# A change to a kernel

A Trainium2 kernel in Tile for eight cores. Each change is traced through the code before it is run; then its result is given, and at the end why.

## The inputs

From the reference program:

~~~python
kernel_name = 'mk_rec_standalone_d1_rec_r8_242de6'
_drawn_inputs = setup_float32
def setup_float32(seed: int=0):
    np.random.seed(seed)
    _w = jnp.asarray
    def _rec_inputs():
        import jax
        import jax.numpy as jnp
        _rk = jax.random.key(0)
        r_x = -0.000718957 + 1.00057 * jax.random.normal(jax.random.fold_in(_rk, 1), (512, 40, 32), jnp.float32)
        return r_x
    r_x = _rec_inputs()
    def _L0_rec_setup():
        import jax, jax.numpy as jnp
        import numpy as np
        B, F0, D = (256, 40, 32)
        LAYER0, LAYER1 = (128, 128)
        key = jax.random.key(0)
        k1, k2, k3 = jax.random.split(key, 3)
        x = jax.random.normal(k1, (B, F0, D), dtype=jnp.float32)
        W0 = jax.random.normal(k2, (F0, F0, LAYER0), dtype=jnp.float32) * 0.05
        b0 = jnp.zeros((LAYER0,), dtype=jnp.float32)
        W1 = jax.random.normal(k3, (F0, LAYER0 // 2, LAYER1), dtype=jnp.float32) * 0.05
        b1 = jnp.zeros((LAYER1,), dtype=jnp.float32)
        return {'x': x, 'W0': W0, 'b0': b0, 'W1': W1, 'b1': b1}
    _L0_rec_all = _L0_rec_setup()
    _L0_rec_in = {k: v for k, v in _L0_rec_all.items() if k in ('W0', 'b0', 'W1', 'b1')}
    del _L0_rec_all
    return {'r_x': r_x, 'L0_rec_W0': _L0_rec_in['W0'], 'L0_rec_b0': _L0_rec_in['b0'], 'L0_rec_W1': _L0_rec_in['W1'], 'L0_rec_b1': _L0_rec_in['b1']}
def setup_float32(seed=0):
    import zlib
    import numpy as np
    out = dict(_drawn_inputs(seed))
    spreads = {'L0_rec_b0': (0.0, 0.312), 'L0_rec_b1': (0.0, 0.1)}
    factors = {}
    for name, (base, spread) in spreads.items():
        noise = np.random.default_rng([zlib.crc32(name.encode()), seed]).standard_normal(out[name].shape)
        drawn = base * np.exp(spread * noise) if base else spread * noise
        out[name] = jnp.asarray(drawn.astype(out[name].dtype))
    for name, factor in factors.items():
        out[name] = (out[name] * factor).astype(out[name].dtype)
    return out
def setup_inputs():
    return {k: jnp.asarray(v).astype(jnp.bfloat16) for k, v in setup_float32(0).items()}
~~~

## The kernel

This version passes the check below.

~~~python
from contextlib import ExitStack
import numpy as np
import ml_dtypes
from concourse import bass, mybir
BF = mybir.dt.bfloat16
F32 = mybir.dt.float32
ACTF = mybir.ActivationFunctionType
ALU = mybir.AluOpType
AX = mybir.AxisListType
F, D, R = 40, 32, 128
NB = 64
CHUNKS = [8, 16, 16, 16, 8]
STARTS = [0, 8, 24, 40, 56]
NT = 7
KR = 120
GD = (1, 8, 15)
GN = (7, 7, 6)
def input_shard_spec():
    return {"r_x": (("core_a", "core_b", "hbm"), None, None)}
def _pairs():
    rows = {}
    for g in range(3):
        for t in range(GN[g]):
            for p in range(39):
                rows[t, 40 * g + p] = divmod(41 * p + GD[g] + t, 40)
    for i in range(F):
        rows[6, 80 + i] = (i, i)
    assert len({frozenset(r) for r in rows.values()}) == 820
    return rows
def _consts():
    sel = np.zeros((104, 4, 128), np.float32)
    cd = np.zeros((128, NT, 56), np.float32)
    for (t, p), (i, j) in _pairs().items():
        base = 64 * (t % 2)
        sel[base + i, t // 2, p] = 1.0
        sel[base + j, t // 2, p] = 1.0
        if i == j:
            cd[p, t, 16 + i] = 2.0
        else:
            cd[p, t, 16 + i] = -1.0
            cd[p, t, 16 + j] = -1.0
    for p in range(64, 80):
        cd[p, 6, p - 64] = 1.0
    selh = np.zeros((128, 4, 128), np.float32)
    for p in range(128):
        for J in range(4):
            selh[4 * (p % 16) + J, J, p] = 1.0
    ident = np.eye(128, dtype=np.float32)
    bf = ml_dtypes.bfloat16
    return (sel.astype(bf).reshape(104, -1),
            np.concatenate([cd.reshape(128, -1), selh.reshape(128, -1), ident], 1).astype(bf))
def _ap(t, offset, dims):
    return bass.AP(tensor=t.tensor, offset=t.offset + offset, ap=[list(d) for d in dims])
def kernel(tc, ins, outs):
    nc = tc.nc
    x, w0, b0, w1, b1 = (ins[k][:] for k in ("r_x", "L0_rec_W0", "L0_rec_b0", "L0_rec_W1", "L0_rec_b1"))
    w0_rows = w0.rearrange("i j s -> (i j) s")
    out = outs[0][:, :].rearrange("(r p) f -> p r f", r=8)
    c_sel, c_rest = _consts()
    d_sel = nc.inline_tensor(c_sel, name="c_sel")
    d_rest = nc.inline_tensor(c_rest, name="c_rest")
    NC = len(CHUNKS)
    ncol = [nb * D for nb in CHUNKS]
    colsl = [slice(s * D, (s + nb) * D) for s, nb in zip(STARTS, CHUNKS)]
    bsl = [slice(s, s + nb) for s, nb in zip(STARTS, CHUNKS)]
    rw = lambda r: r * R
    LO = 1386
    SCR = 2360 - LO
    with (
        tc.sbuf_pool(name="const", bufs=1) as cp,
        tc.sbuf_pool(name="work", bufs=2) as wp,
        tc.tile_pool(name="scr", bufs=1, space=bass.MemoryType.DRAM) as dp,
        tc.psum_pool(name="ps_a", bufs=2) as pa,
        tc.psum_pool(name="ps_b", bufs=1) as pb,
        tc.psum_pool(name="ps_c", bufs=2) as pc,
        ExitStack() as late,
    ):
        xd = [dp.tile([F, n], BF, name=f"xd{c}") for c, n in enumerate(ncol)]
        hd = [dp.tile([64, n], BF, name=f"hd{c}") for c, n in enumerate(ncol)]
        wd = dp.tile([SCR, R], BF, name="wd")
        sel = cp.tile([104, 4, 128], BF, name="sel")
        rest = cp.tile([128, NT * 56 + 512 + 128], BF, name="rest")
        cd = rest[:, 0:NT * 56].rearrange("p (t m) -> p t m", t=NT)
        selh = rest[:, NT * 56:NT * 56 + 512].rearrange("p (j m) -> p j m", j=4)
        ident = rest[:, NT * 56 + 512:]
        xt = [cp.tile([104, n], BF, name=f"xt{c}") for c, n in enumerate((256, 512, 1280))]
        wn = cp.tile([KR, NT, 128], BF, name="wn")
        wt = cp.tile([KR, NT, 128], BF, name="wt")
        v = cp.tile([KR, NT, 128], BF, name="v")
        w1s = [cp.tile([128, 4, 128], BF, name=f"w1s{i}") for i in range(5)]
        bias_b = cp.tile([128, 2], BF, name="bias_b")
        bias = cp.tile([128, 2], F32, name="bias")
        xa = [cp.tile([128, 5, n], BF, name=f"xa{c}") for c, n in enumerate(ncol)]
        ysum0 = cp.tile([128, NB], BF, name="ysum0")
        ysum1 = cp.tile([128, NB], BF, name="ysum1")
        junk = cp.tile([128, 512], BF, name="junk")
        def xcols(c):
            return (xt[c], slice(0, ncol[c])) if c < 2 else (xt[2], slice(colsl[c].start - 768, colsl[c].stop - 768))
        late.enter_context(tc.manual_schedule())
        def load_x(e, t, b_lo, nb, part):
            e.dma_start(out=xt[t][part:part + F, :].rearrange("p (b d) -> p b d", d=D),
                        in_=_ap(x, b_lo * F * D, [[D, F], [F * D, nb], [1, D]]))
        def load_xd(e, c):
            e.dma_start(out=xd[c][:].rearrange("i (b d) -> i b d", d=D),
                        in_=_ap(x, STARTS[c] * F * D, [[D, F], [F * D, CHUNKS[c]], [1, D]]))
        def load_xa(e, c):
            e.dma_start(out=xa[c][:].rearrange("p i n -> p (i n)"),
                        in_=xd[c][:].rearrange("(a i) n -> a (i n)", i=5)[:, None, :].to_broadcast([8, 16, 5 * ncol[c]]))
        def upper(e, g):
            e.dma_start(out=wn[40 * g:40 * g + 39, 0:GN[g], :].rearrange("p t s -> p (t s)"),
                        in_=_ap(w0, rw(GD[g]), [[rw(41), 39], [1, rw(GN[g])]]))
        def lower(e, g):
            n = 40 - GD[g] - GN[g] + 1
            e.dma_start(out=wt[40 * g:40 * g + n, 0:GN[g], :],
                        in_=_ap(w0, rw(40 * GD[g]), [[rw(41), n], [rw(40), GN[g]], [1, R]]))
        def lower_wrapped(e, g):
            n = 40 - GD[g] - GN[g] + 1
            e.dma_start(out=wt[40 * g + n:40 * g + 39, 0:GN[g], :],
                        in_=_ap(wd[:], rw(40 * GD[g] + 41 * n - LO), [[rw(41), 39 - n], [rw(40), GN[g]], [1, R]]))
        def load_w1(e, i):
            e.dma_start(out=w1s[i][:].rearrange("p j s -> p (j s)"),
                        in_=_ap(w1, rw(64 * i), [[rw(320), 8], [rw(4), 16], [1, 4 * R]]))
        sp_, ac, po = nc.sync, nc.scalar, nc.gpsimd
        nc.vector.memset(wn[:], 0.0)
        nc.vector.memset(wt[:], 0.0)
        nc.vector.memset(junk[:], 0.0)
        sp_.dma_start(out=wd[1599 - LO:SCR, :], in_=w0_rows[0:SCR - 1599 + LO, :])
        ac.dma_start(out=wd[0:1599 - LO, :], in_=w0_rows[LO:1599, :])
        load_x(sp_, 0, 0, 8, 0)
        ac.dma_start(out=sel[:].rearrange("p t m -> p (t m)"), in_=d_sel[:, :])
        load_x(sp_, 0, 0, 8, 64)
        ac.dma_start(out=rest[:], in_=d_rest[:, :])
        upper(po, 0)
        upper(po, 1)
        upper(po, 2)
        po.dma_start(out=wn[80:120, 6, :], in_=_ap(w0, 0, [[rw(41), 40], [1, R]]))
        lower(sp_, 0)
        lower(po, 1)
        lower(po, 2)
        lower_wrapped(sp_, 0)
        lower_wrapped(sp_, 1)
        lower_wrapped(sp_, 2)
        load_xd(po, 0)
        load_x(sp_, 1, 8, 16, 0)
        load_x(sp_, 1, 8, 16, 64)
        with nc.allow_non_contiguous_dma(reason="biases"):
            po.dma_start(out=bias_b[:, 0:1], in_=_ap(b0, 0, [[1, 128], [1, 1]]))
        load_xa(sp_, 0)
        load_w1(po, 0)
        load_w1(sp_, 1)
        load_xd(po, 1)
        load_w1(sp_, 2)
        load_w1(po, 3)
        load_w1(sp_, 4)
        load_xd(po, 2)
        load_xa(sp_, 1)
        with nc.allow_non_contiguous_dma(reason="biases"):
            po.dma_start(out=bias_b[:, 1:2], in_=_ap(b1, 0, [[1, 128], [1, 1]]))
        load_x(sp_, 2, 24, 40, 0)
        load_x(sp_, 2, 24, 40, 64)
        load_xd(po, 3)
        load_xd(po, 4)
        for c in (2, 3, 4):
            load_xa(po, c)
        z, r0, h0, h1, hr, sps = {}, {}, {}, {}, {}, {}
        def sums(c, half_):
            if half_ == 0:
                z[c] = wp.tile([128, NT, ncol[c]], BF, name="z")
            xs, cs = xcols(c)
            for t in range(4 * half_, min(4 * half_ + 4, NT)):
                if t % 2 == 0:
                    sps[c, t // 2] = pa.tile([128, 2, 512], F32, name="sp", tag="sp")
                base = 64 * (t % 2)
                nc.tensor.matmul(sps[c, t // 2][:, t % 2, :ncol[c]], lhsT=sel[base:base + F, t // 2, :],
                                 rhs=xs[base:base + F, cs], start=True, stop=True)
        def squares(c, k):
            m = min(2, NT - 2 * k)
            nc.scalar.activation(z[c][:, 2 * k:2 * k + m, :], sps[c, k][:, 0:m, :ncol[c]], ACTF.Square)
        def layer0(c):
            h0[c] = pb.tile([128, 512], F32, name="h0", tag="h0")
            for t in range(NT):
                nc.tensor.matmul(h0[c][:, :ncol[c]], lhsT=v[:, t, :], rhs=z[c][0:KR, t, :], start=t == 0, stop=t == NT - 1)
        def relu0(c):
            r0[c] = wp.tile([128, ncol[c]], BF, name="r0")
            nc.scalar.activation(r0[c][:], h0[c][:, :ncol[c]], ACTF.Relu, bias=bias[:, 0:1], scale=0.5)
        def spread_mm(c):
            hr[c] = wp.tile([128, 4, ncol[c]], BF, name="hr", bufs=3)
            for k in range(2):
                if ncol[c] == 256:
                    sps[c, "h", k] = pc.tile([128, 2, 256], F32, name="sph", tag="h1")
                else:
                    sps[c, "h", k] = pa.tile([128, 2, 512], F32, name="sp", tag="sp")
                for q in range(2):
                    nc.tensor.matmul(sps[c, "h", k][:, q, :ncol[c]], lhsT=selh[0:64, 2 * k + q, :], rhs=r0[c][0:64, :], start=True, stop=True)
        def spread_cp(c, k, e):
            (e.copy if e is nc.scalar else e.tensor_copy)(hr[c][:, 2 * k:2 * k + 2, :], sps[c, "h", k][:, :, :ncol[c]])
        def spread_dma(c):
            hr[c] = wp.tile([128, 4, ncol[c]], BF, name="hr", bufs=3)
            nc.sync.dma_start(out=hd[c][:], in_=r0[c][0:64, :])
            nc.sync.dma_start(out=hr[c][:].rearrange("p j n -> p (j n)"),
                              in_=hd[c][:].rearrange("(b j) n -> b (j n)", j=4)[None, :, :].to_broadcast([8, 16, 4 * ncol[c]]))
        def reduce_d(dst, src):
            with nc.allow_low_precision("sums are accumulated in fp32 and rounded once"):
                nc.vector.tensor_reduce(dst, src.rearrange("p (b d) -> p b d", d=D), axis=AX.X, op=ALU.add)
        def red0(c):
            reduce_d(ysum0[64:128, bsl[c]], r0[c][64:128, :])
        def layer1(c, i):
            if i == 0:
                h1[c] = pc.tile([128, 512], F32, name="h1", tag="h1")
            n = ncol[c]
            z1 = wp.tile([128, 4, n], BF, name="z1", bufs=6)
            nc.vector.tensor_mul(z1[:], hr[c][:], xa[c][:, i, None, :].to_broadcast([128, 4, n]))
            for J in range(4):
                nc.tensor.matmul(h1[c][:, :n], lhsT=w1s[i][:, J, :], rhs=z1[:, J, :], start=(i, J) == (0, 0), stop=(i, J) == (4, 3))
        def relu1(c):
            r0[c, 1] = wp.tile([128, ncol[c]], BF, name="r1")
            nc.scalar.activation(r0[c, 1][:], h1[c][:, :ncol[c]], ACTF.Relu, bias=bias[:, 1:2])
        def red1(c):
            reduce_d(ysum1[:, bsl[c]], r0[c, 1][:])
        def send(lo, hi, k):
            n = hi - lo
            yp = pb.tile([n, 192], F32, name="yp", tag="misc")
            nc.tensor.matmul(yp[:, 0:64], lhsT=ysum0[64:128, lo:hi], rhs=ident[64:128, 64:128], start=True, stop=True)
            nc.tensor.matmul(yp[:, 64:192], lhsT=ysum1[:, lo:hi], rhs=ident[:, :], start=True, stop=True)
            nc.vector.tensor_copy(mine[k][:], yp[:])
            cc.remote_dma_broadcast_einops(every[k][:], mine[k][:], remote_sem=cc.sems[k], repeat="R p f -> S p R f")
        def store(lo, hi, k):
            cc.wait_inc(cc.sems[k], 16, acquire=[every[k][:]])
            nc.sync.dma_start(out=out[lo:hi], in_=every[k][:])
        warm = pb.tile([128, 512], F32, name="warm", tag="h0")
        def keep_warm(k):
            for _ in range(k):
                nc.tensor.matmul(warm[:], lhsT=junk[:, 0:128], rhs=junk[:], start=True, stop=True)
        keep_warm(6)
        dps = pb.tile([128, 128], F32, name="dps", tag="misc")
        nc.scalar.activation(junk[:, 0:1], junk[:, 1:2], ACTF.Square)
        sums(0, 0)
        squares(0, 0)
        squares(0, 1)
        keep_warm(2)
        sums(0, 1)
        keep_warm(2)
        squares(0, 2)
        squares(0, 3)
        sums(1, 0)
        squares(1, 0)
        squares(1, 1)
        nc.vector.tensor_copy(bias[:, 0:1], bias_b[:, 0:1])
        nc.vector.tensor_add(v[:], wn[:], wt[:])
        for t in range(NT):
            nc.tensor.matmul(dps[64:120, :], lhsT=cd[0:KR, t, :], rhs=v[:, t, :], start=t == 0, stop=t == NT - 1)
        nc.vector.tensor_copy(v[64:120, 6, :], dps[64:120, :])
        layer0(0)
        relu0(0)
        sums(1, 1)
        squares(1, 2)
        spread_mm(0)
        spread_cp(0, 0, nc.vector)
        spread_cp(0, 1, nc.scalar)
        squares(1, 3)
        layer0(1)
        relu0(1)
        for c in range(NC):
            if c == 2:
                every = [cp.tile([56, 8, 192], BF, name="every0"), cp.tile([8, 8, 192], BF, name="every1")]
                mine = [cp.tile([56, 192], BF, name="mine0"), cp.tile([8, 192], BF, name="mine1")]
                cc = late.enter_context(tc.collective(
                    replica_groups=[list(range(8))], shared_outs=[e[:] for e in every], sems=2))
            ahead = c + 2 < NC
            if ahead and c:
                sums(c + 2, 0)
                squares(c + 2, 0)
                squares(c + 2, 1)
            layer1(c, 0)
            if c:
                red1(c - 1)
            layer1(c, 1)
            if c == 0:
                spread_mm(1)
                spread_cp(1, 1, nc.scalar)
            elif ahead:
                sums(c + 2, 1)
                squares(c + 2, 2)
                squares(c + 2, 3)
            layer1(c, 2)
            if c == 0:
                red0(0)
            if c == NC - 1:
                send(0, 56, 0)
            layer1(c, 3)
            if c + 1 < NC:
                red0(c + 1)
            layer1(c, 4)
            if c == 0:
                spread_cp(1, 0, nc.vector)
                nc.vector.tensor_copy(bias[:, 1:2], bias_b[:, 1:2])
                relu1(0)
                sums(2, 0)
                squares(2, 0)
                squares(2, 1)
                sums(2, 1)
                squares(2, 2)
                squares(2, 3)
            if 0 < c < NC - 1:
                relu1(c)
            if ahead:
                layer0(c + 2)
                relu0(c + 2)
                spread_dma(c + 2)
            if c == NC - 1:
                store(0, 56, 0)
        relu1(NC - 1)
        red1(NC - 1)
        send(56, 64, 1)
        store(56, 64, 1)
~~~

## The check

Each version is built for the chip and then run in the instruction-level simulator with its race detector on. The run must end, and the outputs must be finite and agree with the reference within bounds. A version can fail by a data race, a semaphore race, a deadlock, NaN or inf, wrong values, a read of memory that it has not written, or a refusal by the build. The simulator fills memory that was never written with NaN and refuses most reads of bytes that still belong to an earlier tile. Tile gives a tile its slot at its first write; tiles of one tag take their slots in the order in which the code first writes them, while other ready work may be reordered; a deadlock over slots is found when the kernel is built. The race detector takes semaphore waits and drains, with what follows from them, as order. Queue order serves between TensorE's matmuls and transposes, except in the row-tile case below; on another engine it does not order a compute instruction's write after an earlier compute instruction's read, whatever the distance. It also counts as data races, when nothing orders them, two engines on one PSUM bank and 32-partition quadrant, reads included; two matmuls from different row tiles of one tiling mode into one bank and quadrant; and two Pool instructions in which different Q7 cores both read or both write the same 16 partitions, the cores being counted from each operand's start partition. A wait on an engine's compute instruction covers its earlier compute instructions. Most reads of SBUF or PSUM bytes last written under another tensor's name are refused, padding included.

## Change 1, to the kernel above

~~~diff
--- before.py
+++ after.py
@@ -9,8 +9,9 @@
 AX = mybir.AxisListType
 F, D, R = 40, 32, 128
 NB = 64
-CHUNKS = [8, 16, 16, 16, 8]
-STARTS = [0, 8, 24, 40, 56]
+CHUNKS = [8, 8, 16, 16, 8, 8]
+STARTS = [sum(CHUNKS[:c]) for c in range(len(CHUNKS))]
+BY_PE = 3
 NT = 7
 KR = 120
 GD = (1, 8, 15)
@@ -41,14 +42,15 @@
             cd[p, t, 16 + j] = -1.0
     for p in range(64, 80):
         cd[p, 6, p - 64] = 1.0
-    selh = np.zeros((128, 4, 128), np.float32)
+    selh = np.zeros((64, 4, 128), np.float32)
     for p in range(128):
         for J in range(4):
             selh[4 * (p % 16) + J, J, p] = 1.0
     ident = np.eye(128, dtype=np.float32)
     bf = ml_dtypes.bfloat16
     return (sel.astype(bf).reshape(104, -1),
-            np.concatenate([cd.reshape(128, -1), selh.reshape(128, -1), ident], 1).astype(bf))
+            np.concatenate([cd.reshape(128, -1), ident], 1).astype(bf),
+            selh.astype(bf).reshape(64, -1))
 def _ap(t, offset, dims):
     return bass.AP(tensor=t.tensor, offset=t.offset + offset, ap=[list(d) for d in dims])
 def kernel(tc, ins, outs):
@@ -56,9 +58,10 @@
     x, w0, b0, w1, b1 = (ins[k][:] for k in ("r_x", "L0_rec_W0", "L0_rec_b0", "L0_rec_W1", "L0_rec_b1"))
     w0_rows = w0.rearrange("i j s -> (i j) s")
     out = outs[0][:, :].rearrange("(r p) f -> p r f", r=8)
-    c_sel, c_rest = _consts()
+    c_sel, c_rest, c_selh = _consts()
     d_sel = nc.inline_tensor(c_sel, name="c_sel")
     d_rest = nc.inline_tensor(c_rest, name="c_rest")
+    d_selh = nc.inline_tensor(c_selh, name="c_selh")
     NC = len(CHUNKS)
     ncol = [nb * D for nb in CHUNKS]
     colsl = [slice(s * D, (s + nb) * D) for s, nb in zip(STARTS, CHUNKS)]
@@ -79,11 +82,11 @@
         hd = [dp.tile([64, n], BF, name=f"hd{c}") for c, n in enumerate(ncol)]
         wd = dp.tile([SCR, R], BF, name="wd")
         sel = cp.tile([104, 4, 128], BF, name="sel")
-        rest = cp.tile([128, NT * 56 + 512 + 128], BF, name="rest")
+        rest = cp.tile([128, NT * 56 + 128], BF, name="rest")
         cd = rest[:, 0:NT * 56].rearrange("p (t m) -> p t m", t=NT)
-        selh = rest[:, NT * 56:NT * 56 + 512].rearrange("p (j m) -> p j m", j=4)
-        ident = rest[:, NT * 56 + 512:]
-        xt = [cp.tile([104, n], BF, name=f"xt{c}") for c, n in enumerate((256, 512, 1280))]
+        ident = rest[:, NT * 56:]
+        selh = cp.tile([64, 4, 128], BF, name="selh")
+        xt = [cp.tile([104, n], BF, name=f"xt{c}") for c, n in enumerate((ncol[0], ncol[1], sum(ncol[2:])))]
         wn = cp.tile([KR, NT, 128], BF, name="wn")
         wt = cp.tile([KR, NT, 128], BF, name="wt")
         v = cp.tile([KR, NT, 128], BF, name="v")
@@ -95,7 +98,7 @@
         ysum1 = cp.tile([128, NB], BF, name="ysum1")
         junk = cp.tile([128, 512], BF, name="junk")
         def xcols(c):
-            return (xt[c], slice(0, ncol[c])) if c < 2 else (xt[2], slice(colsl[c].start - 768, colsl[c].stop - 768))
+            return (xt[c], slice(0, ncol[c])) if c < 2 else (xt[2], slice(colsl[c].start - colsl[2].start, colsl[c].stop - colsl[2].start))
         late.enter_context(tc.manual_schedule())
         def load_x(e, t, b_lo, nb, part):
             e.dma_start(out=xt[t][part:part + F, :].rearrange("p (b d) -> p b d", d=D),
@@ -126,9 +129,9 @@
         nc.vector.memset(junk[:], 0.0)
         sp_.dma_start(out=wd[1599 - LO:SCR, :], in_=w0_rows[0:SCR - 1599 + LO, :])
         ac.dma_start(out=wd[0:1599 - LO, :], in_=w0_rows[LO:1599, :])
-        load_x(sp_, 0, 0, 8, 0)
+        load_x(sp_, 0, 0, CHUNKS[0], 0)
         ac.dma_start(out=sel[:].rearrange("p t m -> p (t m)"), in_=d_sel[:, :])
-        load_x(sp_, 0, 0, 8, 64)
+        load_x(sp_, 0, 0, CHUNKS[0], 64)
         ac.dma_start(out=rest[:], in_=d_rest[:, :])
         upper(po, 0)
         upper(po, 1)
@@ -141,8 +144,9 @@
         lower_wrapped(sp_, 1)
         lower_wrapped(sp_, 2)
         load_xd(po, 0)
-        load_x(sp_, 1, 8, 16, 0)
-        load_x(sp_, 1, 8, 16, 64)
+        load_x(sp_, 1, STARTS[1], CHUNKS[1], 0)
+        load_x(sp_, 1, STARTS[1], CHUNKS[1], 64)
+        sp_.dma_start(out=selh[:].rearrange("p j m -> p (j m)"), in_=d_selh[:, :])
         with nc.allow_non_contiguous_dma(reason="biases"):
             po.dma_start(out=bias_b[:, 0:1], in_=_ap(b0, 0, [[1, 128], [1, 1]]))
         load_xa(sp_, 0)
@@ -156,11 +160,11 @@
         load_xa(sp_, 1)
         with nc.allow_non_contiguous_dma(reason="biases"):
             po.dma_start(out=bias_b[:, 1:2], in_=_ap(b1, 0, [[1, 128], [1, 1]]))
-        load_x(sp_, 2, 24, 40, 0)
-        load_x(sp_, 2, 24, 40, 64)
-        load_xd(po, 3)
-        load_xd(po, 4)
-        for c in (2, 3, 4):
+        load_x(sp_, 2, STARTS[2], NB - STARTS[2], 0)
+        load_x(sp_, 2, STARTS[2], NB - STARTS[2], 64)
+        for c in range(3, NC):
+            load_xd(po, c)
+        for c in range(2, NC):
             load_xa(po, c)
         z, r0, h0, h1, hr, sps = {}, {}, {}, {}, {}, {}
         def sums(c, half_):
@@ -185,15 +189,21 @@
             nc.scalar.activation(r0[c][:], h0[c][:, :ncol[c]], ACTF.Relu, bias=bias[:, 0:1], scale=0.5)
         def spread_mm(c):
             hr[c] = wp.tile([128, 4, ncol[c]], BF, name="hr", bufs=3)
+            n = ncol[c]
             for k in range(2):
-                if ncol[c] == 256:
-                    sps[c, "h", k] = pc.tile([128, 2, 256], F32, name="sph", tag="h1")
+                if c == 0:
+                    ps = pc.tile([128, 2, n], F32, name="sph", tag="h1")[:]
+                elif n <= 256:
+                    if k == 0:
+                        both = pa.tile([128, 4, 256], F32, name="sp", tag="sp")
+                    ps = both[:, 2 * k:2 * k + 2, :n]
                 else:
-                    sps[c, "h", k] = pa.tile([128, 2, 512], F32, name="sp", tag="sp")
+                    ps = pa.tile([128, 2, 512], F32, name="sp", tag="sp")[:, :, :n]
+                sps[c, "h", k] = ps
                 for q in range(2):
-                    nc.tensor.matmul(sps[c, "h", k][:, q, :ncol[c]], lhsT=selh[0:64, 2 * k + q, :], rhs=r0[c][0:64, :], start=True, stop=True)
+                    nc.tensor.matmul(ps[:, q, :], lhsT=selh[:, 2 * k + q, :], rhs=r0[c][0:64, :], start=True, stop=True)
         def spread_cp(c, k, e):
-            (e.copy if e is nc.scalar else e.tensor_copy)(hr[c][:, 2 * k:2 * k + 2, :], sps[c, "h", k][:, :, :ncol[c]])
+            (e.copy if e is nc.scalar else e.tensor_copy)(hr[c][:, 2 * k:2 * k + 2, :], sps[c, "h", k])
         def spread_dma(c):
             hr[c] = wp.tile([128, 4, ncol[c]], BF, name="hr", bufs=3)
             nc.sync.dma_start(out=hd[c][:], in_=r0[c][0:64, :])
@@ -242,74 +252,73 @@
         keep_warm(2)
         squares(0, 2)
         squares(0, 3)
+        nc.vector.tensor_add(v[:], wn[:], wt[:])
+        nc.vector.tensor_copy(bias[:, 0:1], bias_b[:, 0:1])
+        for t in range(NT):
+            nc.tensor.matmul(dps[64:120, :], lhsT=cd[0:KR, t, :], rhs=v[:, t, :], start=t == 0, stop=t == NT - 1)
+        nc.vector.tensor_copy(v[64:120, 6, :], dps[64:120, :])
         sums(1, 0)
         squares(1, 0)
         squares(1, 1)
-        nc.vector.tensor_copy(bias[:, 0:1], bias_b[:, 0:1])
-        nc.vector.tensor_add(v[:], wn[:], wt[:])
-        for t in range(NT):
-            nc.tensor.matmul(dps[64:120, :], lhsT=cd[0:KR, t, :], rhs=v[:, t, :], start=t == 0, stop=t == NT - 1)
-        nc.vector.tensor_copy(v[64:120, 6, :], dps[64:120, :])
         layer0(0)
         relu0(0)
         sums(1, 1)
         squares(1, 2)
+        squares(1, 3)
         spread_mm(0)
         spread_cp(0, 0, nc.vector)
         spread_cp(0, 1, nc.scalar)
-        squares(1, 3)
         layer0(1)
         relu0(1)
         for c in range(NC):
             if c == 2:
-                every = [cp.tile([56, 8, 192], BF, name="every0"), cp.tile([8, 8, 192], BF, name="every1")]
-                mine = [cp.tile([56, 192], BF, name="mine0"), cp.tile([8, 192], BF, name="mine1")]
+                last = STARTS[NC - 1]
+                every = [cp.tile([n, 8, 192], BF, name=f"every{n}") for n in (last, NB - last)]
+                mine = [cp.tile([n, 192], BF, name=f"mine{n}") for n in (last, NB - last)]
                 cc = late.enter_context(tc.collective(
                     replica_groups=[list(range(8))], shared_outs=[e[:] for e in every], sems=2))
             ahead = c + 2 < NC
-            if ahead and c:
+            if ahead:
                 sums(c + 2, 0)
                 squares(c + 2, 0)
+                if c == 0:
+                    spread_mm(1)
+                    spread_cp(1, 0, nc.scalar)
+                    spread_cp(1, 1, nc.scalar)
                 squares(c + 2, 1)
             layer1(c, 0)
             if c:
                 red1(c - 1)
             layer1(c, 1)
-            if c == 0:
-                spread_mm(1)
-                spread_cp(1, 1, nc.scalar)
-            elif ahead:
+            if ahead:
                 sums(c + 2, 1)
                 squares(c + 2, 2)
                 squares(c + 2, 3)
             layer1(c, 2)
-            if c == 0:
-                red0(0)
+            red0(c)
             if c == NC - 1:
-                send(0, 56, 0)
+                send(0, last, 0)
             layer1(c, 3)
-            if c + 1 < NC:
-                red0(c + 1)
+            if ahead and c:
+                layer0(c + 2)
+                relu0(c + 2)
+                if c + 2 >= BY_PE:
+                    spread_dma(c + 2)
             layer1(c, 4)
             if c == 0:
-                spread_cp(1, 0, nc.vector)
                 nc.vector.tensor_copy(bias[:, 1:2], bias_b[:, 1:2])
-                relu1(0)
-                sums(2, 0)
-                squares(2, 0)
-                squares(2, 1)
-                sums(2, 1)
-                squares(2, 2)
-                squares(2, 3)
-            if 0 < c < NC - 1:
+            if c < NC - 1:
                 relu1(c)
-            if ahead:
-                layer0(c + 2)
-                relu0(c + 2)
-                spread_dma(c + 2)
+            if c == 0:
+                layer0(2)
+                relu0(2)
+            if ahead and c + 2 < BY_PE:
+                spread_mm(c + 2)
+                spread_cp(c + 2, 0, nc.vector)
+                spread_cp(c + 2, 1, nc.scalar)
             if c == NC - 1:
-                store(0, 56, 0)
+                store(0, last, 0)
         relu1(NC - 1)
         red1(NC - 1)
-        send(56, 64, 1)
-        store(56, 64, 1)
+        send(last, NB, 1)
+        store(last, NB, 1)
~~~

### Trace

1. The hunks in order:
 - CHUNKS becomes [8, 8, 16, 16, 8, 8], STARTS is computed, and BY_PE = 3 is new.
 - `selh` shrinks to 64 rows and leaves `rest` for its own constant, SBUF tile and DMA.
 - `xt` widths, `xcols` and the `load_x` calls are parametrised. The `load_xd`/`load_xa` loops run to NC.
 - `spread_mm` picks PSUM by case (tag h1, one `both` tile of tag sp, or two sp tiles) and stores APs. `spread_cp` uses them.
 - `v` and `dps` move ahead of `sums(1, 0)`, and `squares(1, 3)` ahead of `spread_mm(0)`.
 - In the loop, `red0(c)`, `layer0(c + 2)`, `relu0` and the spreads move. `every`/`mine` are sized from `last`.

2. Shapes. STARTS is 0, 8, 16, 32, 48, 56; ncol is 256, 256, 512, 512, 256, 256; the sum is 64 batches. `xt` widths are 256, 256, 1536. The third load covers 64 - 16 = 48 batches, which is 1536 columns. `xcols(5)` gives 1792 - 512 = 1280 to 1536, in bounds. `xcols(2)` gives 0 to 512. Is every `xd`/`xa` written? xd 0, 1, 2 are explicit and 3 to 5 come from the loop; xa 0 and 1 are explicit and 2 to 5 come from the loop. All six are covered.

3. Constants. `c_rest` is 392 + 128 = 520 columns, and `rest` is 7·56 + 128 = 520. `ident = rest[:, 392:]` matches. The largest selh row is 4·15 + 3 = 63, so 64 rows suffice. `d_selh` is [64, 512] and the tile is 64 by 4·128. The sync DMA writes all of `selh` before any matmul names it. Operands `selh[:, 2 * k + q, :]` and `r0[c][0:64, :]` both have K = 64 starting at partition 0, a legal pair. SBUF: rest loses 1024 bytes and selh adds 1024; xt stays at 2048 columns in total and xa at 5·2048. Growth is negligible.

4. PSUM space. sp holds 2 slots of 4 KiB, `both` [128, 4, 256] fp32 is also 4 KiB, and h1 tiles stay at 2 KiB. Banks: 4 + 2 (h0, misc) + 2 = 8. In `both`, k = 0 takes the first bank and k = 1 the second, so each matmul of 256 columns stays within a bank. Two start flags in one bank: the second clears written-bits there, but the Trainium skill's PSUM page says only bits are cleared, not data, and nothing accumulates in these groups. That closes.

5. Does `both` exist when k = 1? It is a local set at k = 0 in the same call, and n does not change between trips. Yes.

6. Row tiles. `sums` writes bank 0 of an sp slot from base 0 and bank 1 from base 64. `spread_mm(1)` writes both banks from row 0. Could bank 1 meet an unordered row-64 matmul? `both` follows sps[2,1] in tag order and takes the slot of sps[2,0], whose reader `squares(2, 0)` reads both banks after its matmuls. The slot wait on that read orders the pair. For sps[c,3] only bank 0 is written, and bank 1's earlier tenant was read before its release. Closed.

7. sp slots in trip c = 0. PE: sums(2,0) takes the slots of sps[1,2] and sps[1,3], whose squares are already earlier on ScalarE. `both` waits for squares(2,0). ScalarE: squares(2,0), two copies, squares(2,1). Then sps[2,2] waits for the copies and sps[2,3] for squares(2,1). PE never waits for a ScalarE instruction that itself needs later PE work. At the trip's end spread_mm(2) takes two slots, freed by squares(2,2) and squares(2,3); its copies, one on VectorE and one on ScalarE, precede sums(3,0). No cycle.

8. Is the prologue order a cycle? VectorE: add v, bias copy, dps copy, spread_cp(0,0). PE: sums(0), dps, sums(1,0), layer0(0), sums(1,1), spread_mm(0), layer0(1). ScalarE: squares(0), squares(1,0), squares(1,1), relu0(0), squares(1,2), squares(1,3), spread_cp(0,1), relu0(1). Each wait points backward. `bias[:, 0:1]` is written before relu0(0); `v[64:120, 6, :]` is patched before layer0(0). `keep_warm` ends before h0 passes from warm to h0[0].

9. r0 has 2 slots. r0[2] at the end of c = 0 needs r0[0]: spread_mm(0) and `red0(0)` precede it. r0[3] is written at c = 1 after layer1(1,3) and needs `red0(1)`, which follows layer1(1,2), plus spread_mm(1) from c = 0. r0[4] needs red0(2) and spread_mm(2). r0[5] at c = 3 needs red0(3) and the hd DMA of chunk 3, issued at c = 1. All are earlier, hence no slot deadlock.

10. z has 2 slots. z[2] needs layer0(0), z[3] needs layer0(1), z[4] at c = 2 needs layer0(2), z[5] at c = 3 needs layer0(3) issued at c = 1. hr has 3 slots: 0, 1, 2 filled by c = 0's end; hr[3] at c = 1 needs the products of chunk 0, hr[4] those of chunk 1, hr[5] at c = 3 those of chunk 2. h1: sph0, sph1, h1[0], h1[1], h1[2], each freed by a copy or relu1 in the preceding trips. All hold.

11. Spread coverage: c = 0 and 1 by PE before their layer1, c = 2 by `c + 2 < BY_PE` in trip 0, c = 3, 4, 5 by `spread_dma` in trips 1, 2, 3. layer1(1,0) reads hr[1], whose four planes both ScalarE copies wrote. hr[2] likewise gets planes 0 to 1 and 2 to 3. No unwritten read remains.

12. Biases and sums. The copy of column 1 precedes relu1(0). relu1 runs for c = 0 to 4 in the loop and for 5 after it; red1(c - 1) covers 0 to 4 by trip 5. `send(0, 56, 0)` at c = 5 reads columns 0 to 55: red0(0..4) and red1(0..4) are already issued. The last send reads 56 to 63 after red0(5) and red1(5). Does red0(5) come before it? Yes, after layer1(5,2).

13. Collective: `last` = 56, so shapes [56, 8, 192] and [8, 8, 192] and names every56/every8 are distinct and the sizes equal the former ones. It is still entered at c = 2, before the first send. Two sems, one use each.

14. DMA queues: load_xa(sp_, 1) waits for xd1 on the Pool queue, which waits for nothing on sync that comes later. Pool's xa 2 to 5 wait for its own xd loads through tracked DRAM tiles. No circular wait.

15. Weighing: nothing found fails. The riskiest new access is spread_mm(1) writing `both` over banks that row-64 matmuls used; the slot wait on squares(2,0) closes it. The moved reductions and slots all wait backward. The forecast is a pass.

Verdict before the run: it passes the check (chance of passing: 88 in 100).

### Result

The version passed the check.

## Why change 1 passed

A near version read memory that it had not written, or went out of bounds:

~~~text
concourse.bass_interp.WorkerFailure: Worker process crashed during simulation: 1 (exit code 1), 2 (exit code 1), 3 (exit code 1), 4 (exit code 1), 5 (exit code 1), 6 (exit code 1), 7 (exit code 1), 8 (exit code 1)
Worker 1 raised RuntimeError: Attempt to read data for sbuf tensor bias_139 (id: 21) accessed memory that's uninitialized
(The other workers' errors are in this exception's `raised`, and on stderr.)
~~~

From that version to this one:

~~~diff
--- before.py
+++ after.py
@@ -306,8 +306,9 @@
                     spread_dma(c + 2)
             layer1(c, 4)
+            if c == 0:
+                nc.vector.tensor_copy(bias[:, 1:2], bias_b[:, 1:2])
             if c < NC - 1:
                 relu1(c)
             if c == 0:
-                nc.vector.tensor_copy(bias[:, 1:2], bias_b[:, 1:2])
                 layer0(2)
                 relu0(2)
~~~

The easiest place to break was the second bias column. `relu1(c)` reads `bias[:, 1:2]`, and the change rebuilds the tail of the loop body around that call. Its first use is in trip c = 0, so the column must be written before that call in code order.

The printed version does this: after `layer1(c, 4)` comes `if c == 0:` with `nc.vector.tensor_copy(bias[:, 1:2], bias_b[:, 1:2])`, and only then `if c < NC - 1:` with `relu1(c)`. Tile records the write before the read and orders ScalarE behind the VectorE copy.

The near version had the copy below `relu1(c)`, in the later `if c == 0:` next to `layer0(2)`. There the first `relu1(0)` reads a column that nothing has yet written; Tile can only keep the later copy behind that read. All eight workers crashed, and the one error printed, that of worker 1, names `bias_139` as uninitialized, which fits these lines and no others that differ.

Column 0 is filled before `relu0(0)`, by `nc.vector.tensor_copy(bias[:, 0:1], bias_b[:, 0:1])`. The rule comes from the message and the check: most reads of never-written SBUF, this bias operand's among them, are refused.

On a chip. No chip run of this version is shown, and a pass in the simulator leaves that open.

The trace in hindsight. The forecast was right. Step 12 decided it: "The copy of column 1 precedes relu1(0)". That is the line the near version had misplaced, though step 15 named `spread_mm(1)` as the riskiest access.

Step 9 holds in "r0[5] at c = 3 needs red0(3)": `red0(c)` runs after `layer1(c, 2)` and r0[5] is written after `layer1(3, 3)`, which is in order, and the "hd DMA of chunk 3", the other of r0[3]'s two readers, is issued at c = 1.

Recounted: widths 256, 256, 1536; `rest` 520 columns; eight PSUM banks; `last` = 56. The pass settles the doubt on a slot deadlock, which is found when the kernel is built, and the one on the row tiles in `both`, the latter for the simulator only.

To carry over. When a loop body is reordered, find the first trip's first read of each one-time setup value, here a bias column, and check that its write comes earlier in code order.
